# A change to a kernel

A Trainium2 kernel in raw Bass. Each change is traced through the code before it is run; then its result is given, and at the end why.

## The inputs

The reference program's inputs, by name, type and shape:

~~~text
L0_attn_x: float32 [4, 1024, 256]
L0_attn_W_qkv: float32 [256, 768]
L0_attn_b_qkv: float32 [768]
L0_attn_W_proj: float32 [256, 256]
L0_attn_b_proj: float32 [256]
L0_ffn_wqkv: float32 [2, 256, 1536]
L0_ffn_q_scale: float32 [2, 64]
L0_ffn_k_scale: float32 [2, 64]
L0_ffn_wo: float32 [2, 512, 256]
L0_ffn_ln_g: float32 [2, 256]
L0_ffn_ln_b: float32 [2, 256]
L0_ffn_w1: float32 [2, 256, 1364]
L0_ffn_b1: float32 [2, 1364]
L0_ffn_w2: float32 [2, 682, 256]
L0_ffn_b2: float32 [2, 256]
L1_attn_Wq: float32 [256, 256]
L1_attn_Wk: float32 [256, 256]
L1_attn_Wv: float32 [256, 256]
L1_attn_Wo: float32 [256, 256]
L1_attn_rel_emb: float32 [32, 16]
L1_ffn_weight: float32 [256, 256]
L1_ffn_bias: float32 [256]
L2_attn_W_in: float32 [256, 800]
L2_attn_conv_k: float32 [4, 1, 288]
L2_attn_theta: float32 [1, 1, 32, 8, 8]
L2_attn_decay_slopes: float32 [28]
L2_attn_anchor_slopes: float32 [4]
L2_attn_score_scale: float32 [32]
L2_attn_W_re: float32 [8, 8]
L2_attn_W_im: float32 [8, 8]
L2_attn_norm_scale: float32 [16]
L2_attn_W_out: float32 [256, 256]
L2_ffn_router_w: float32 [256, 16]
L2_ffn_wg_r: float32 [16, 256, 64]
L2_ffn_wu_r: float32 [16, 256, 64]
L2_ffn_wd_r: float32 [16, 64, 256]
L2_ffn_wg_s: float32 [2, 256, 128]
L2_ffn_wu_s: float32 [2, 256, 128]
L2_ffn_wd_s: float32 [2, 128, 256]
L3_attn_nu_log: float32 [128]
L3_attn_theta_log: float32 [128]
L3_attn_gamma_log: float32 [128]
L3_attn_B_re: float32 [128, 256]
L3_attn_B_im: float32 [128, 256]
L3_attn_C_re: float32 [256, 128]
L3_attn_C_im: float32 [256, 128]
L3_attn_D: float32 [256, 256]
L3_ffn_wqkv: float32 [2, 256, 1536]
L3_ffn_q_scale: float32 [2, 64]
L3_ffn_k_scale: float32 [2, 64]
L3_ffn_wo: float32 [2, 512, 256]
L3_ffn_ln_g: float32 [2, 256]
L3_ffn_ln_b: float32 [2, 256]
L3_ffn_w1: float32 [2, 256, 1364]
L3_ffn_b1: float32 [2, 1364]
L3_ffn_w2: float32 [2, 682, 256]
L3_ffn_b2: float32 [2, 256]
~~~

## The kernel

This version passes the check below. Parts that the changes do not touch are left out, as marked.

~~~python
from contextlib import ExitStack
import numpy as np
import concourse.bass as bass
from concourse import mybir
ALU = mybir.AluOpType
ACT = mybir.ActivationFunctionType
F32 = mybir.dt.float32
F16 = mybir.dt.float16
BF16 = mybir.dt.bfloat16
U32 = mybir.dt.uint32
I32 = mybir.dt.int32
AX_X = mybir.AxisListType.X
P = 128
B = 4
T = 1024
# ... lines 16 to 18 left out
NT = T // P
CH = 512
# ... lines 21 to 31 left out
class Pool_:
    def __init__(self, nc, ctx, stage):
        self.nc, self.ctx, self.stage, self.sems = nc, ctx, stage, []
        ctx.callback(self.release)
        self.sp_unread, self.dve_unread, self.pool_unread = (self.sem(n) for n in ("sp_unread", "dve_unread", "pool_unread"))
# ... lines 37 to 39 left out
    def sb(self, name, shape, dt=F32):
        return self.ctx.enter_context(self.nc.sbuf_tensor(f"{self.stage}_{name}", shape, dt))
    def ps(self, name, shape=(P, 512)):
        return self.ctx.enter_context(self.nc.psum_tensor(f"{self.stage}_{name}", list(shape), F32))
    def sem(self, name):
        s = self.nc.alloc_semaphore(f"{self.stage}_{name}")
        self.sems.append(s)
        return s
def apart(eng, unread):
    eng.sem_inc(unread, 1)
def pipelined(eng, count, steps, parts):
    def run(it, i):
        for lag, fn in parts:
            if i >= lag:
                if i - lag < steps:
                    fn(it, i - lag)
            elif it is not first:
                fn(it - 1, i - lag + steps)
    first = 0
    for i in range(steps):
        run(first, i)
    with eng.Fori(1, count) as it:
        for i in range(steps):
            run(it, i)
    for i in range(steps, steps + max(lag for lag, _ in parts)):
        run(count - 1, i)
# ... lines 66 to 69 left out
def make_identity(nc, g, ident, made):
    g.memset(ident[:], 0.0)
    g.drain()
    g.affine_select(out=ident[:], in_=ident[:], compare_op=ALU.not_equal, fill=1.0, base=0,
# ... lines 74 to 86 left out
class Tail:
    def __init__(self, nc, pl, out, res, base=None, bias=None, norm=True, y_ring=2, t_ring=2, tp=None, final=None):
        self.nc, self.pl, self.out, self.res, self.base, self.bias, self.norm = nc, pl, out, res, base, bias, norm
# ... lines 90 to 106 left out
        self.ident = pl.sb("ident", [P, P])
# ... lines 108 to 120 left out
    def load(self, sp, it, u):
        s = u % IN
        sp.wait_ge(self.z_done, it * NT + (u + 1))
        apart(sp, self.pl.sp_unread)
# ... lines 125 to 127 left out
    def constants(self, g):
        make_identity(self.nc, g, self.ident, self.ident_made)
# ... lines 130 to 178 left out
    def turn(self, t, it, u):
# ... lines 180 to 184 left out
        for kt in range(KT):
            ins = t.transpose(self.tp[u % self.t_ring][:, kt * P:(kt + 1) * P],
                              self.xn[:, u % LN, kt * P:(kt + 1) * P], self.ident[:])
# ... lines 188 to 195 left out
    def store(self, s, it, u):
# ... lines 197 to 204 left out
        s.activation(self.xt[:, sl, :], self.tp[u % self.t_ring][:, 0:C], ACT.Copy).then_inc(self.xt_done, 1)
# ... lines 206 to 213 left out
def stage_enter(nc, x, act0, acts):
    with ExitStack() as ctx:
        pl = Pool_(nc, ctx, "enter")
# ... lines 217 to 219 left out
        ident = pl.sb("ident", [P, P])
# ... lines 221 to 227 left out
        def _(sp):
# ... lines 229 to 236 left out
            with sp.Fori(0, B) as it:
                for u in range(NT):
                    sp.wait_ge(t_done, it * NT + (u + 1))
                    apart(sp, pl.sp_unread)
# ... lines 241 to 244 left out
        def _(g):
            g.memset(zero[:], 0.0).then_inc(zeroed, 1)
            make_identity(nc, g, ident, made)
        @block.tensor
        def _(t):
            t.sem_inc(t_done, IN)
            t.wait_ge(made, 1)
            with t.Fori(0, B) as it:
                for u in range(NT):
                    t.wait_ge(x_in[u % IN], it * (NT // IN * 16) + (u // IN + 1) * 16)
                    t.wait_ge(xt_done, it * NT + (u + 1))
                    for kt in range(KT):
                        ins = t.transpose(tp[u % 2][:, kt * P:(kt + 1) * P], xin[:, u % IN, kt * P:(kt + 1) * P], ident[:])
                    ins.then_inc(t_done, 1)
        @block.scalar
        def _(s):
# ... lines 261 to 263 left out
            with s.Fori(0, B) as it:
                for u in range(NT):
# ... lines 266 to 268 left out
                    s.activation(xt[:, si, :], tp[sl][:], ACT.Copy).then_inc(xt_done, 1)
# ... lines 270 to 274 left out
def stage_project(nc, name, src, width, w, out, res, base=None, bias=None, norm=True, act=ACT.Copy,
                  final=None):
    F = width // P
    with ExitStack() as ctx:
        pl = Pool_(nc, ctx, name)
# ... lines 280 to 289 left out
        def _(sp):
            sp.dma_start(w_sb[:], w.rearrange("(k p) n -> p k n", p=P)).then_inc(w_in, 16)
            tail.load_const(sp)
            with sp.Fori(0, B) as it:
                for u in range(NT):
                    s = u % IN
                    sp.wait_ge(a_turned, it * NT + (u + 1))
                    apart(sp, pl.sp_unread)
# ... lines 298 to 303 left out
        def _(t):
# ... lines 305 to 307 left out
            def turn_in(it, u):
# ... lines 309 to 311 left out
                for k in range(F):
                    ins = t.transpose(a_ps[s][:, k * P:(k + 1) * P], a_in[:, u % IN, k * P:(k + 1) * P], tail.ident[:])
# ... lines 314 to 321 left out
            pipelined(t, B, NT, ((0, turn_in), (1, product), (LN + 1, lambda it, u: tail.turn(t, it, u))))
        @block.scalar
        def _(s):
# ... lines 325 to 331 left out
            pipelined(s, B, NT, ((0, move_in), (LN + 1, lambda it, u: tail.store(s, it, u))))
            tail.finish(s)
        @block.vector
        def _(v):
            tail.prime_dve(v)
            combine = lambda it, u: tail.combine(v, it, u)
            pipelined(v, B, NT, ((0, combine),))
def stage_qkv(nc, name, act_in, wq, wk, wv, wqs, wks, bias, rope, q_s, k_s, v_s, scale):
    roped = rope is not None
    with ExitStack() as ctx:
        pl = Pool_(nc, ctx, name)
# ... lines 343 to 357 left out
        o_out = [pl.sem(f"o_out{i}") for i in range(2)]
# ... lines 359 to 370 left out
        def _(sp):
# ... lines 372 to 379 left out
            with sp.Fori(0, B) as it:
                for c in range(2):
                    sp.wait_ge(v_done, it * NT + (c * 4 + 4))
                    apart(sp, pl.sp_unread)
# ... lines 384 to 386 left out
        def _(t):
            t.sem_inc(v_done, NT)
            t.wait_ge(w_in, nw)
            with t.Fori(0, B) as it:
# ... lines 391 to 406 left out
        def split_high(v, s, it, c, j):
            v.drain()
            v.wait_ge(o_out[s], it * 192 + (c * 2 + j // 2 + 1) * 48)
# ... lines 410 to 413 left out
        def _(g):
            g.sem_inc(o_used, 2)
            with g.Fori(0, B) as it:
                for i in range(8):
                    s = i % 2
                    g.wait_ge(o_high, it * 8 + (i + 1))
                    apart(g, pl.pool_unread)
# ... lines 421 to 425 left out
        def _(v):
# ... lines 427 to 429 left out
            with v.Fori(0, B) as it:
# ... lines 431 to 456 left out
        def _(a):
            for i in range(2):
                a.sem_inc(o_out[i], 48)
                a.sem_inc(vo_out[i], 16)
            with a.Fori(0, B) as it:
                for c in range(2):
                    for j, (m, w) in enumerate(steps):
                        s, n = j % 2, it * 8 + (c * 4 + j)
                        a.wait_ge(o_used, n + 3)
                        for t0, nt, part in K_STACK if w else Q_STACK:
                            a.dma_start((k_s if w else q_s)[m * P:(m + 1) * P, t0:t0 + nt, bass.ds(it * T + c * CH, CH)],
                                        parts[:, s, part:part + 1, :].to_broadcast([P, nt, CH]) if w else
                                        parts[:, s, part:part + nt, :]).then_inc(o_out[s], 16)
# ... lines 470 to 473 left out
            for i in range(2):
                a.wait_ge(o_out[i], 48 + 192 * B)
                a.wait_ge(vo_out[i], 16 + 64 * B)
def stage_attention(nc, name, H, hd, ranges, window, q_s, k_s, v_s, o_s, scale=1.0):
    with ExitStack() as ctx:
        pl = Pool_(nc, ctx, name)
        EL = [(hh, bb) for hh in range(2) for bb in range(B)]
        NE = len(EL)
        R = 4
        ST = len(EL) * NT
        kn = [ranges[j % NT][1] - ranges[j % NT][0] for j in range(ST)]
        groups = [(j, g0, min(g0 + 4, kn[j])) for j in range(ST) for g0 in range(0, kn[j], 4)]
        G = len(groups)
        first = {j: [g for g in range(G) if groups[g][0] == j] for j in range(ST)}
        KW = max(kn) * P
        per_head = window.per_head
        narrow = hd <= 16
        K = TERMS * hd if narrow else hd
        VW = PARTS * hd if narrow else hd
        qk = pl.sb("qk", [K, 2, 2, T], BF16 if narrow else F32)
        V = pl.sb("V", [P, 2, NT, hd])
        V_parts = pl.sb("V_parts", [P, 2, PARTS, NT, hd], BF16)
        win = pl.sb("win", [P, 2 if per_head else 1, window.width])
        s_ps = [pl.ps(f"s{i}", (P, max(KW, 512))) for i in range(2)]
        S = pl.sb("S", [P, R, KW])
        E = pl.sb("E", [P, R, KW])
        pt = [pl.ps(f"pt{i}") for i in range(2)]
        PT_R = 8
        PT_high, PT_low = pl.sb("PT_high", [P, PT_R, 512], F16), pl.sb("PT_low", [P, PT_R, 512], F16)
        o_ps = [pl.ps(f"o{i}", (P, NT * VW)) for i in range(2)]
        nmax = pl.sb("nmax", [P, R])
        rsum = pl.sb("rsum", [P, 2, NT])
        rinv = pl.sb("rinv", [P, NT])
        O = pl.sb("O", [P, 2, NT, hd])
        ident = pl.sb("ident", [P, P])
# ... lines 509 to 511 left out
        s_done = pl.sem("s_done")
        masked = pl.sem("masked")
        exped = pl.sem("exped")
# ... lines 515 to 517 left out
        pv_done = pl.sem("pv_done")
# ... lines 519 to 521 left out
        o_out = [pl.sem(f"o_out{i}") for i in range(2)]
        block = ctx.enter_context(nc.Block())
        @block.sync
        def _(sp):
            with sp.Fori(0, H // 2) as it:
                for e, (hh, bb) in enumerate(EL):
                    s = e % 2
                    sp.wait_ge(o_done, it * NE + (e + 1))
                    apart(sp, pl.sp_unread)
                    row, col = it * (2 * hd) + hh * hd, bb * T
                    for i, x in enumerate((q_s, k_s)):
                        rows = (x.rearrange("f t c -> (f t) c")[bass.ds(row * TERMS, K), col:col + T] if narrow else
                                x[bass.ds(row, hd), col:col + T])
                        sp.dma_start(qk[:, s, i, :], rows).then_inc(head_in[s], 16)
                    sp.dma_start(V[:, s], v_s[col:col + T, bass.ds(row, hd)].rearrange("(t p) d -> p t d", p=P)
                                 ).then_inc(head_in[s], 16)
                    if per_head and bb == 0:
                        sp.wait_ge(o_done, it * NE + (e + 1))
                        apart(sp, pl.sp_unread)
                        window.load(sp, win[:, hh, :], it * 2 + hh).then_inc(win_in[hh], 16)
        @block.gpsimd
        def _(g):
            make_identity(nc, g, ident, ident_made)
            if not per_head:
                window.make(g, win[:, 0, :]).then_inc(win_made, 1)
            with g.Fori(0, H // 2) as it:
                for e in range(NE):
                    s = e % 2
                    g.wait_ge(head_in[s], it * (NE * 24) + (e // 2 + 1) * 48)
                    apart(g, pl.pool_unread)
                    for part in range(PARTS):
                        g.tensor_copy(V_parts[:, s, part], V[:, s])
                        g.drain()
                        if part < PARTS - 1:
                            g.tensor_tensor(V[:, s], V[:, s], V_parts[:, s, part], ALU.subtract)
# ... lines 557 to 559 left out
        def _(t):
            t.sem_inc(pt_done, G)
            t.sem_inc(pv_done, PT_R)
            t.sem_inc(o_done, 2)
            t.wait_ge(ident_made, 1)
            def scores(it, j):
# ... lines 566 to 568 left out
                t.wait_ge(masked, it * ST + (j + 1))
                k0, w = ranges[u][0] * P, kn[j] * P
                for c in range(0, w, 512):
                    d = min(c + 512, w)
                    ins = t.matmul(s_ps[j % 2][:, c:d], qk[:, s, 0, u * P:(u + 1) * P], qk[:, s, 1, k0 + c:k0 + d],
                                   start=True, stop=True)
                ins.then_inc(s_done, 1)
            def turn(it, j):
                t.wait_ge(exped, it * ST + (j + 1 + R))
                for g in first[j]:
                    _, b0, b1 = groups[g]
                    t.wait_ge(low_done, it * G + (g + 1))
                    for kb in range(b0, b1):
                        ins = t.transpose(pt[g % 2][:, (kb - b0) * P:(kb - b0 + 1) * P], E[:, j % R, kb * P:(kb + 1) * P], ident[:])
                    ins.then_inc(pt_done, 1)
            def values(it, j):
# ... lines 585 to 588 left out
                for g in first[j]:
                    _, b0, b1 = groups[g]
                    t.wait_ge(low_done, it * G + (g + 3))
                    for kb in range(b0, b1):
                        kt = ranges[u][0] + kb
                        for PT in (PT_high, PT_low):
                            lhsT = PT[:, g % PT_R, (kb - b0) * P:(kb - b0 + 1) * P]
                            start, stop = kb == 0 and PT is PT_high, kb == kn[j] - 1 and PT is PT_low
                            if narrow:
                                ins = t.matmul(o_ps[s][:, u * VW:(u + 1) * VW].rearrange("p (k d) -> p k d", k=PARTS), lhsT,
                                               V_parts[:, s, :, kt, :], start=start, stop=stop)
                                continue
                            for part in range(PARTS):
                                ins = t.matmul(o_ps[s][:, u * hd:(u + 1) * hd], lhsT, V_parts[:, s, part, kt, :],
                                               start=start and part == 0, stop=stop and part == PARTS - 1)
                    ins.then_inc(pv_done, 1)
                if u == NT - 1:
                    t.drain().then_inc(o_done, 1)
            pipelined(t, H // 2, ST, ((0, scores), (4, values), (2, turn)))
        def high_part(a, it, g):
# ... lines 609 to 611 left out
            a.wait_ge(pv_done, it * G + (g + 1))
            a.activation(PT_high[:, g % PT_R, 0:w], pt[g % 2][:, 0:w], ACT.Copy, scale=PSCALE).then_inc(high_done, 1)
# ... lines 614 to 620 left out
        def _(v):
            v.sem_inc(masked, 2)
# ... lines 623 to 626 left out
            def mask(it, j):
# ... lines 628 to 630 left out
                w, w0 = kn[j] * P, window.start(u)
                v.wait_ge(s_done, it * ST + (j + 1))
                v.wait_ge(exped, it * ST + (j + 1))
                apart(v, pl.dve_unread)
                v.tensor_tensor_reduce(out=S[:, j % R, 0:w], in0=s_ps[j % 2][:, 0:w],
                                       in1=win[:, hh if per_head else 0, w0:w0 + w], scale=-scale, scalar=BIG,
                                       op0=ALU.add, op1=ALU.min, accum_out=nmax[:, j % R:j % R + 1]).then_inc(masked, 1)
# ... lines 638 to 640 left out
            def divide(it, j):
# ... lines 642 to 645 left out
                v.wait_ge(exped, it * ST + (e * NT + NT + R))
                v.tensor_scalar(rinv[:], rsum[:, s, :], PSCALE, None, ALU.mult)
                v.drain()
                v.reciprocal(rinv[:], rinv[:])
                v.drain()
                v.wait_ge(o_done, it * NE + (e + 3))
                v.wait_ge(o_out[s], it * (NE * 8) + (e // 2 + 1) * 16)
                sums = o_ps[s][:].rearrange("p (t d) -> p t d", t=NT)
                if narrow:
                    v.tensor_reduce(out=O[:, s], in_=o_ps[s][:].rearrange("p (t k d) -> p t d k", t=NT, k=PARTS),
# ... lines 656 to 658 left out
                v.tensor_tensor(O[:, s], sums, rinv[:].unsqueeze(2).to_broadcast([P, NT, hd]),
                                ALU.mult).then_inc(o_used, 1)
                v.drain()
            pipelined(v, H // 2, ST, ((0, mask), (2, lows), (5, divide)))
        @block.scalar
        def _(a):
            a.sem_inc(exped, R)
            for i in range(2):
                a.sem_inc(o_out[i], 16)
            def exp(it, j):
                e, s, u = j // NT, j // NT % 2, j % NT
                w = kn[j] * P
                if u == 0:
                    a.wait_ge(o_used, it * NE + (e + 1))
                a.wait_ge(masked, it * ST + (j + 3))
                a.wait_ge(pt_done, it * G + (first[(j - R) % ST][-1] + 1 + (G if j >= R else 0)))
                a.activation(E[:, j % R, 0:w], S[:, j % R, 0:w], ACT.Exp, bias=nmax[:, j % R:j % R + 1],
                             scale=-1.0, accum_out=rsum[:, s, u:u + 1]).then_inc(exped, 1)
# ... lines 677 to 679 left out
            def store(it, j):
# ... lines 681 to 685 left out
                a.dma_start(o_s[bb * T:(bb + 1) * T, bass.ds(it * (2 * hd) + hh * hd, hd)
                                ].rearrange("(t p) d -> p t d", p=P), O[:, s]).then_inc(o_out[s], 16)
            pipelined(a, H // 2, ST, ((0, exp), (1, highs), (7, store)))
            for i in range(2):
                a.wait_ge(o_out[i], 16 + 16 * B * H // 2)
class CausalWindow:
    per_head = False
    width = T
    def start(self, u):
        return (NT - 1 - u) * P
    def make(self, g, win):
        g.memset(win, 0.0)
        g.drain()
        return g.affine_select(out=win, in_=win, compare_op=ALU.is_ge, fill=-1.0e9, base=T - P,
                               pattern=[[-1, T]], channel_multiplier=1)
class LocalWindow:
    per_head = False
    width = 2 * P
    def start(self, u):
        return P if u == 0 else 0
    def make(self, g, win):
        g.memset(win, 0.0)
        g.drain()
        g.affine_select(out=win, in_=win, compare_op=ALU.is_ge, fill=-1.0e30, base=P, pattern=[[-1, 2 * P]],
                        channel_multiplier=1)
        g.drain()
        return g.affine_select(out=win, in_=win, compare_op=ALU.is_ge, fill=-1.0e30, base=0, pattern=[[1, 2 * P]],
                               channel_multiplier=-1)
def stage_local_attention(nc, name, q_s, k_s, v_s, oT_s, scale):
    PAIRS, hd, R, PT_R = 4, 64, 4, 4
    ST = B * NT
    keys = [(max(u - 1, 0), u + 1) for u in range(NT)]
    kn = [keys[j % NT][1] - keys[j % NT][0] for j in range(ST)]
    window = LocalWindow()
    with ExitStack() as ctx:
        pl = Pool_(nc, ctx, name)
        qk = pl.sb("qk", [P, 2, 2, T])
        V = pl.sb("V", [P, 2, NT, P])
# ... lines 724 to 740 stand in the diff
            return j % 4 == 1
        def move_pt(eng, copy, it, j):
            n, w = it * ST + j, 2 * kn[j] * P
            eng.wait_ge(pt_done, n + 1 + R)
            eng.wait_ge(pv_done, n + 1 + 2 * NT - PT_R)
            copy(PT[:, j % PT_R, 0:w], pt[j % 2][:, 0:w]).then_inc(pt_moved, 1)
        @block.sync
        def _(sp):
            def load(it, b):
                s = b % 2
                sp.wait_ge(pv_done, it * ST + (b + 1) * NT)
                apart(sp, pl.sp_unread)
                for i, x in enumerate((q_s, k_s)):
                    sp.dma_start(qk[:, s, i, :], x[bass.ds(it * P, P), b * T:(b + 1) * T]).then_inc(head_in[s], 16)
                sp.dma_start(V[:, s], v_s[b * T:(b + 1) * T, bass.ds(it * P, P)].rearrange("(t p) d -> p t d", p=P)
# ... lines 756 to 762 stand in the diff
            pipelined(sp, PAIRS, B, ((0, load), (2, store)))
            for i in range(2):
                sp.wait_ge(o_out[i], 32 + 64 * PAIRS)
        @block.gpsimd
# ... lines 767 to 780 stand in the diff
            t.sem_inc(pv_done, 2 * NT)
            t.wait_ge(ident_made, 1)
            def scores(it, j):
                b, u, n = j // NT, j % NT, it * ST + j
                s = b % 2
                if u == 0:
                    t.wait_ge(head_in[s], it * 96 + (b // 2 + 1) * 48)
                t.wait_ge(masked, 2 * n + 2)
                k0, w = keys[u][0] * P, kn[j] * P
                for h in range(2):
                    f = slice(h * hd, (h + 1) * hd)
                    t.matmul(s_ps[j % 2][h][:, 0:w], qk[f, s, 0, u * P:(u + 1) * P], qk[f, s, 1, k0:k0 + w],
# ... lines 793 to 799 stand in the diff
                        c = (h * kn[j] + kb) * P
                        ins = t.transpose(pt[j % 2][:, c:c + P], E[:, j % R, h, kb * P:(kb + 1) * P], ident[:])
# ... lines 802 to 814 stand in the diff
        @block.vector
# ... lines 816 to 821 stand in the diff
                for h in range(2):
                    v.wait_ge(s_done, 2 * n + (h + 1))
                    v.wait_ge(exped, 2 * n + (h + 1))
                    apart(v, pl.dve_unread)
                    v.tensor_tensor_reduce(out=S[:, j % R, h, 0:w], in0=s_ps[j % 2][h][:, 0:w], in1=win[:, w0:w0 + w],
# ... lines 827 to 834 stand in the diff
            pipelined(v, PAIRS, ST, ((0, mask), (1, invert), (3, move)))
        @block.scalar
# ... lines 837 to 847 stand in the diff
                                 scale=-1.0, accum_out=rsum[:, j % R, h:h + 1]).then_inc(exped, 1)
            def move(it, j):
# ... lines 850 to 862 stand in the diff
    NC = B * T // CH
    with ExitStack() as ctx:
        pl = Pool_(nc, ctx, name)
        w_sb = pl.sb("w", [P, KO, C])
        oT = pl.sb("oT", [P, 2, KO, CH])
        rs = pl.sb("rs", [P, 2, 4, C])
        z = pl.sb("z", [P, 2, 4, C])
        y = [pl.ps(f"y{i}", (P, C)) for i in range(4)]
        w_in = pl.sem("w_in")
        o_in, r_in, z_out = ([pl.sem(f"{n}{i}") for i in range(2)] for n in ("o_in", "r_in", "z_out"))
        y_done, z_done = pl.sem("y_done"), pl.sem("z_done")
        block = ctx.enter_context(nc.Block())
        @block.sync
        def _(sp):
            sp.dma_start(w_sb[:], w.rearrange("(k p) n -> p k n", p=P)).then_inc(w_in, 16)
            with sp.Fori(0, B) as it:
                for c in range(2):
                    sp.wait_ge(z_done, it * NT + (c * 4 + 4))
                    apart(sp, pl.sp_unread)
                    sp.dma_start(oT[:, c], oT_s.rearrange("(k p) t -> p k t", p=P)[:, :, bass.ds(it * T + c * CH, CH)]
                                 ).then_inc(o_in[c], 16)
                    sp.dma_start(rs[:, c], rows_of(res, it, c * CH, CH).rearrange("(q p) c -> p q c", p=P)
                                 ).then_inc(r_in[c], 16)
        @block.tensor
        def _(t):
            t.wait_ge(w_in, 16)
            with t.Fori(0, B) as it:
                for u in range(NT):
                    c, q = u // 4, u % 4
                    if q == 0:
                        t.wait_ge(o_in[c], it * 16 + 16)
                    t.wait_ge(z_done, it * NT + (u + 1 + 4))
                    for k in range(KO):
                        ins = t.matmul(y[q][:], oT[:, c, k, q * P:(q + 1) * P], w_sb[:, k, :], start=k == 0, stop=k == KO - 1)
                    ins.then_inc(y_done, 1)
        @block.vector
        def _(v):
            v.sem_inc(z_done, NT)
            with v.Fori(0, B) as it:
# ... lines 902 to 909 left out
        def _(a):
            for i in range(2):
                a.sem_inc(z_out[i], 16)
            with a.Fori(0, B) as it:
# ... lines 914 to 927 left out
def stage_bias_windows(nc, rel_emb, onehot, line, skewed):
# ... lines 929 to 931 left out
    with ExitStack() as ctx:
        pl = Pool_(nc, ctx, "bias")
# ... lines 934 to 950 left out
        def _(sp):
# ... lines 952 to 956 left out
            with sp.Fori(0, H // 2) as it:
                for s in range(2):
                    sp.wait_ge(turned, it * 2 + (s + 1))
                    apart(sp, pl.sp_unread)
# ... lines 961 to 963 left out
        def _(t):
# ... lines 965 to 971 left out
            with t.Fori(0, H // 2) as it:
# ... lines 973 to 979 left out
        def _(v):
# ... lines 981 to 983 left out
            with v.Fori(0, H // 2) as it:
# ... lines 985 to 989 left out
        def _(a):
            for i in range(2):
                a.sem_inc(win_out[i], 16)
            with a.Fori(0, H // 2) as it:
# ... lines 994 to 998 left out
def stage_qkv_rotary(nc, name, act_in, w, q_scale, k_scale, rot, q_s, k_s, v_s):
    H, hd = 8, 64
    W = H * hd
    with ExitStack() as ctx:
        pl = Pool_(nc, ctx, name)
        w_sb = pl.sb("w", [P, KT, 3 * W])
        rt = pl.sb("rt", [P, NT, 4, hd])
        sc = pl.sb("sc", [P, 4, hd])
# ... lines 1007 to 1012 left out
        ident = pl.sb("ident", [P, P])
# ... lines 1014 to 1033 left out
        def _(sp):
            sp.dma_start(w_sb[:], w.rearrange("(k p) n -> p k n", p=P)).then_inc(w_in, 16)
            sp.dma_start(rt[:], rot.rearrange("(t p) a d -> p t a d", p=P)).then_inc(w_in, 16)
            for a, x in enumerate((q_scale, k_scale)):
                sp.dma_start(sc[:, 2 * a, :], x.partition_broadcast(P)).then_inc(w_in, 16)
                for half in range(2):
                    sp.dma_start(sc[:, 2 * a + 1, half * (hd // 2):(half + 1) * (hd // 2)],
                                 x[(1 - half) * (hd // 2):(2 - half) * (hd // 2)].partition_broadcast(P)).then_inc(w_in, 16)
            with sp.Fori(0, B) as it:
                for c in range(2):
                    sp.wait_ge(v_done, it * NT + (c * 4 + 4))
                    apart(sp, pl.sp_unread)
# ... lines 1046 to 1048 left out
        def _(g):
            make_identity(nc, g, ident, made)
            g.sem_inc(qn_done, 2)
            with g.Fori(0, B) as it:
                for u in range(NT):
# ... lines 1054 to 1058 left out
                    g.tensor_tensor(qn[:, s, :].rearrange("p (h d) -> p h d", h=2 * H),
                                    t1[:, s, :].rearrange("p (h d) -> p h d", h=2 * H),
                                    rn[:, s, :].unsqueeze(2).to_broadcast([P, 2 * H, hd]), ALU.mult).then_inc(qn_done, 1)
        @block.tensor
        def _(t):
# ... lines 1064 to 1082 left out
            def turn(it, m):
                t.wait_ge(qn_done, it * NT + (m + 3))
                for o in range(2):
                    t.wait_ge(qo_done, it * (2 * NT) + (2 * m + o + 1))
                    for j in range(4):
                        ins = t.transpose(tr_ps[o][:, j * P:(j + 1) * P],
                                          qn[:, m % 2, o * W + j * P:o * W + (j + 1) * P], ident[:])
                    ins.then_inc(turned, 1)
            pipelined(t, B, NT, ((0, products), (LAG, turn)))
        @block.scalar
        def _(a):
# ... lines 1094 to 1103 left out
            def values(it, u):
# ... lines 1105 to 1107 left out
                a.activation(vo[:, s, :], v_ps[s][:], ACT.Copy).then_inc(vo_done, 1)
                a.wait_ge(vo_done, n + 3)
                a.dma_start(v_s[bass.ds(it * T + u * P, P), :], vo[:, s, :]).then_inc(vo_out[s], 16)
            def turned_out(it, m):
                for o in range(2):
# ... lines 1113 to 1115 left out
                    a.activation(qo[:, o, :], tr_ps[o][:], ACT.Copy).then_inc(qo_done, 1)
# ... lines 1117 to 1119 left out
            pipelined(a, B, NT, ((0, squares), (0, values), (LAG, turned_out)))
# ... lines 1121 to 1124 left out
        def _(v):
# ... lines 1126 to 1128 left out
            v.tensor_tensor(rt[:], rt[:], sc[:].unsqueeze(1).to_broadcast([P, NT, 4, hd]), ALU.mult)
            v.drain()
            heads = lambda a: a.rearrange("p (o h d) -> p o h d", o=2, h=H)
            with v.Fori(0, B) as it:
                for u in range(NT):
# ... lines 1134 to 1138 left out
                    apart(v, pl.dve_unread)
                    x, table = heads(qk_ps[s][:]), rt[:, u].rearrange("p (o a) d -> p o a d", a=2)
                    v.tensor_tensor(heads(t1[:, s, :]), x, table[:, :, 0, :].unsqueeze(2).to_broadcast([P, 2, H, hd]), ALU.mult)
                    hh = hd // 2
                    for d in range(2):
                        ins = v.tensor_tensor(heads(t2[:, s, :])[:, :, :, d * hh:(d + 1) * hh], x[:, :, :, (1 - d) * hh:(2 - d) * hh],
                                              table[:, :, 1, d * hh:(d + 1) * hh].unsqueeze(2).to_broadcast([P, 2, H, hh]), ALU.mult)
# ... lines 1146 to 1149 left out
def stage_gated_ffn(nc, name, act_in, ln_g, ln_b, w1, b1, w2, b2, out, base=None, final=None):
# ... lines 1151 to 1153 left out
    with ExitStack() as ctx:
        pl = Pool_(nc, ctx, name)
# ... lines 1156 to 1176 left out
        def batches(eng, batch):
            with eng.Fori(0, B - 1) as it:
# ... lines 1179 to 1181 left out
        def _(sp):
# ... lines 1183 to 1186 left out
            def rows_in(it, c):
                for q in range(4):
                    u = c * 4 + q
                    sp.wait_ge(hn_done, it * NT + (u + 1))
                    apart(sp, pl.sp_unread)
# ... lines 1192 to 1250 left out
        def _(t):
# ... lines 1252 to 1254 left out
            def turn(it, c):
                if final is None:
                    t.wait_ge(tail.xt_done, it * NT + 2)
                for q in range(4):
# ... lines 1259 to 1261 left out
                    for kt in range(KT):
                        ins = t.transpose(h_ps[q % 2][:, kt * P:(kt + 1) * P], hn[:, q, kt * P:(kt + 1) * P], tail.ident[:])
# ... lines 1264 to 1329 left out
class MxQuantiser:
    def __init__(self, nc, pl, width):
        self.width, self.n = width, width // 32
        sb = lambda name, w: pl.sb("mx_" + name, [P, w])
        self.mx, self.s, self.r = sb("mx", self.n), sb("s", self.n), sb("r", self.n)
        self.y, self.st, self.u, self.q, self.d = (sb(n, width) for n in ("y", "st", "u", "q", "d"))
    def run(self, v, out, x):
# ... lines 1337 to 1339 left out
        wide = lambda a: a.unsqueeze(2).to_broadcast([P, nb, 32])
# ... lines 1341 to 1347 left out
        v.reciprocal(r, s)
# ... lines 1349 to 1368 left out
def stage_mx_project(nc, name, src, w, out, res, bias):
    F, G = C // P, 4
    with ExitStack() as ctx:
        pl = Pool_(nc, ctx, name)
# ... lines 1373 to 1383 left out
        def _(sp):
            sp.dma_start(w_raw[:], w.rearrange("(k p) n -> p k n", p=P)).then_inc(w_in, 16)
            tail.load_const(sp)
            with sp.Fori(0, B) as it:
                for c in range(2):
                    sp.wait_ge(aq_done, it * 2 + (c + 1))
                    apart(sp, pl.sp_unread)
# ... lines 1391 to 1397 left out
        def _(t):
# ... lines 1399 to 1401 left out
            for o in range(F):
                for i in range(F):
                    ins = t.transpose(a_ps[o][:, i * P:(i + 1) * P], w_q[:, o, i * P:(i + 1) * P], tail.ident[:])
                ins.then_inc(w_turned, 1)
            t.wait_ge(wT_done, F)
            def turn_in(it, u):
# ... lines 1408 to 1410 left out
                for k in range(F):
                    ins = t.transpose(a_ps[u % 2][:, k * P:(k + 1) * P], aq[:, u // G, u % G, k * P:(k + 1) * P], tail.ident[:])
# ... lines 1413 to 1420 left out
            pipelined(t, B, NT, ((0, turn_in), (1, product), (LN + 1, lambda it, u: tail.turn(t, it, u))))
        @block.scalar
        def _(s):
            s.sem_inc(aT_done, 2)
            tail.prime_act(s)
            for o in range(F):
                s.wait_ge(w_turned, o + 1)
                s.activation(w_sb[:, :, o * P:(o + 1) * P], a_ps[o][:].rearrange("p (i o) -> p i o", i=F),
                             ACT.Copy).then_inc(wT_done, 1)
            def move_in(it, u):
# ... lines 1431 to 1433 left out
                s.activation(aT[:, u % 2, :], a_ps[u % 2][:], ACT.Copy).then_inc(aT_done, 1)
            pipelined(s, B, NT, ((0, move_in), (LN + 1, lambda it, u: tail.store(s, it, u))))
            tail.finish(s)
        @block.vector
        def _(v):
# ... lines 1439 to 1451 left out
            pipelined(v, B, 2, ((0, quantise), (1, combine)))
# ... lines 1453 to 1456 left out
def stage_state_inputs(nc, act_in, w_in_, conv, slopes, score_scale, dist, mix, rec):
    ZC = C + K
    QC = KQ * HM * 2
    with ExitStack() as ctx:
        pl = Pool_(nc, ctx, "state_in")
# ... lines 1462 to 1475 left out
        upto, after = pl.sb("upto", [P, P]), pl.sb("after", [P, P])
# ... lines 1477 to 1493 left out
        def _(sp):
# ... lines 1495 to 1500 left out
            with sp.Fori(0, B) as it:
                for c in range(2):
                    sp.wait_ge(zq_done, it * NT + (c * 4 + 4))
                    apart(sp, pl.sp_unread)
# ... lines 1505 to 1516 left out
        def _(t):
# ... lines 1518 to 1541 left out
            pipelined(t, B, NT, ((0, products), (1, running)))
        @block.vector
        def _(v):
# ... lines 1545 to 1553 left out
            for i in range(2):
                for q in range(KQ):
                    v.tensor_copy(am[:, i, q], ab[:, i, :].unsqueeze(2).to_broadcast([P, SH, SM]))
# ... lines 1557 to 1562 left out
            v.reciprocal(s2[:], s1[:])
# ... lines 1564 to 1578 left out
            v.tensor_tensor(tw[:], tw[:], acc[:].unsqueeze(1).to_broadcast([P, NT, K]), ALU.mult)
# ... lines 1580 to 1599 left out
            def weights(it, u):
# ... lines 1601 to 1604 left out
                v.reciprocal(r[:, s, :, 3 * P + 16:], den[:].rearrange("p (g k) -> p g k", g=2)).then_inc(rec_done, 1)
                v.drain()
            pipelined(v, B, NT, ((0, scores), (1, weights)))
        @block.scalar
        def _(a):
# ... lines 1610 to 1614 left out
            def decayed(it, u):
# ... lines 1616 to 1618 left out
                a.activation(r[:, s, :, 0:P], z_ps[s][:, 0:C].rearrange("p (g e) -> p g e", g=2), ACT.Copy).then_inc(kv_done, 1)
# ... lines 1620 to 1629 left out
            pipelined(a, B, NT, ((0, decayed), (1, store)))
            for i in range(2):
                a.wait_ge(rec_out[i], 16 + 16 * B * NT // 2)
def stage_state_scan(nc, rec, theta, y_s):
    W = 16 * HM
    ST = 2 * NT
    with ExitStack() as ctx:
        pl = Pool_(nc, ctx, "scan")
        th = pl.sb("th", [P, 2 * W])
        R = 8
        r = pl.sb("r", [P, R, REC])
# ... lines 1641 to 1647 left out
        upto, after = pl.sb("upto", [P, P]), pl.sb("after", [P, P])
# ... lines 1649 to 1651 left out
        r_in = [pl.sem(f"r_in{i}") for i in range(R)]
# ... lines 1653 to 1666 left out
        def _(sp):
            sp.dma_start(th[:], theta.partition_broadcast(P)).then_inc(th_in, 16)
            with sp.Fori(0, B) as it:
                for j in range(ST):
                    g, u = j // NT, j % NT
                    sp.wait_ge(y_done, it * ST + (j + 1))
                    apart(sp, pl.sp_unread)
                    sp.dma_start(r[:, j % R, :], rec[bass.ds(it * T + u * P, P), g * REC:(g + 1) * REC]).then_inc(r_in[j % R], 16)
        @block.gpsimd
        def _(g):
# ... lines 1677 to 1692 left out
            def weigh(it, m):
                g.wait_ge(trig_done, it * ST + (m + 3))
                g.wait_ge(c_done[0], it * ST + (m + 1))
                g.tensor_tensor(X[:, m % 4, 0, :].rearrange("p (k e) -> p k e", k=16),
                                cs[:, m % 2, :].rearrange("p (k e) -> p k e", k=16),
                                r[:, m % R, 3 * P:3 * P + 16].unsqueeze(2).to_broadcast([P, 16, HM]), ALU.mult
# ... lines 1699 to 1702 left out
            pipelined(g, B, ST, ((1, weigh), (0, fraction), (2, add)))
        @block.tensor
        def _(t):
# ... lines 1706 to 1708 left out
            with t.Fori(0, B) as it:
# ... lines 1710 to 1722 left out
        def _(a):
# ... lines 1724 to 1737 left out
            def store(it, m):
                a.wait_ge(y_done, it * ST + (m + 1 + R))
                a.dma_start(y_s[bass.ds(it * T + (m % NT) * P, P), (m // NT) * P:(m // NT + 1) * P],
                            y[:, m % 2, :]).then_inc(y_out[m % 2], 16)
            pipelined(a, B, ST, ((0, trig), (3, store)))
# ... lines 1743 to 1745 left out
        def _(v):
# ... lines 1747 to 1749 left out
            v.sem_inc(y_done, R)
# ... lines 1751 to 1753 left out
            def phase(it, j):
                n, g = it * ST + j, j // NT
                v.wait_ge(r_in[j % R], it * (ST // R * 16) + (j // R + 1) * 16)
                v.wait_ge(f_done, n + 1)
                v.tensor_tensor(khm(ph[:, j % 2, :]), khm(th[:, g * W:(g + 1) * W]),
                                r[:, j % R, 0:P].rearrange("p (k h) -> p k h", k=16).unsqueeze(3).to_broadcast([P, 16, SH, SM]),
# ... lines 1760 to 1762 left out
            def weigh(it, j):
                v.wait_ge(trig_done, it * ST + (j + 3))
                v.wait_ge(c_done[1], it * ST + (j + 1))
                v.tensor_tensor(X[:, j % 4, 1, :].rearrange("p (k e) -> p k e", k=16),
                                sn[:, j % 2, :].rearrange("p (k e) -> p k e", k=16),
                                r[:, j % R, 3 * P:3 * P + 16].unsqueeze(2).to_broadcast([P, 16, HM]), ALU.mult
                                ).then_inc(x_done[1], 1)
            def read(it, j):
                n = it * ST + j
                v.wait_ge(sum_done, n + 1)
                for i, dst in enumerate((pr, pi)):
                    v.wait_ge(c_done[i], n + 4)
                    q = r[:, j % R, (1 + i) * P:(2 + i) * P].rearrange("p (q e) -> p q e", q=2).unsqueeze(2).to_broadcast([P, 2, 8, HM])
                    v.tensor_tensor(dst[:, j % 2, :].rearrange("p (q r e) -> p q r e", q=2, r=8),
                                    cum[i][:].rearrange("p (q r e) -> p q r e", q=2, r=8), q, ALU.mult).then_inc(c_used[i], 1)
            def reduce(it, j):
# ... lines 1779 to 1782 left out
                v.tensor_tensor(y[:, j % 2, :].rearrange("p (k h) -> p k h", k=16), ys[:, j % 2, :].rearrange("p (k h) -> p k h", k=16),
                                r[:, j % R, 3 * P + 16:].unsqueeze(2).to_broadcast([P, 16, SH]), ALU.mult).then_inc(y_done, 1)
            pipelined(v, B, ST, ((0, phase), (1, weigh), (2, read), (3, reduce)))
def stage_experts(nc, act_in, router, wg, wu, wd, out):
    NE, NR, NJ = 16, 8, 10
    W = NJ * P
    with ExitStack() as ctx:
        pl = Pool_(nc, ctx, "moe")
# ... lines 1791 to 1817 left out
        def _(sp):
# ... lines 1819 to 1821 left out
            with sp.Fori(0, B) as it:
                for c in range(2):
                    sp.wait_ge(tail.y_done, it * NT + (c * 4 + 4))
                    apart(sp, pl.sp_unread)
# ... lines 1826 to 1841 left out
        def _(t):
# ... lines 1843 to 1845 left out
            def up(it, c):
# ... lines 1847 to 1856 left out
                for k, j in enumerate(order):
                    n = it * (2 * NJ) + (c * NJ + k)
                    if k == 2:
                        t.wait_ge(comb_done, nc_ + 1)
                        for q in range(4):
                            ins = t.transpose(m_ps[0:NE, q * P:(q + 1) * P], comb[:, q, :], tail.ident[:])
# ... lines 1863 to 1887 left out
            pipelined(t, B, 2, ((0, up), (0, ready), (1, turn), (0, down)))
        @block.scalar
        def _(a):
            tail.prime_act(a)
            a.sem_inc(combT_done, 1)
            def up(it, c):
# ... lines 1894 to 1896 left out
                for k, j in enumerate(order):
                    n = it * (2 * NJ) + (c * NJ + k)
                    if k == 2:
                        a.wait_ge(comb_turned, nc_ + 1)
                        a.activation(combT[:], m_ps[0:NE, :], ACT.Copy).then_inc(combT_done, 1)
# ... lines 1902 to 1907 left out
            pipelined(a, B, 2, ((0, up), (1, store)))
            tail.finish(a)
        @block.vector
        def _(v):
# ... lines 1912 to 1914 left out
            wide = lambda a: a.unsqueeze(2).to_broadcast([P, 4, NE])
            def route(it, c):
# ... lines 1917 to 1925 left out
                v.reciprocal(rs[:], sm[:])
# ... lines 1927 to 1939 left out
                v.reciprocal(rs[:], sm[:])
# ... lines 1941 to 1949 left out
            with v.Fori(0, B) as it:
# ... lines 1951 to 1989 left out
def stage_recurrence(nc, act_in, logs, bre, bim, cre, cim, d, out):
    with ExitStack() as ctx:
        pl = Pool_(nc, ctx, "lru")
# ... lines 1993 to 2016 left out
        def _(sp):
# ... lines 2018 to 2023 left out
            with sp.Fori(0, B) as it:
                for c in range(2):
                    sp.wait_ge(tail.y_done, it * NT + (c * 4 + 4))
                    apart(sp, pl.sp_unread)
# ... lines 2028 to 2032 left out
        def _(q):
# ... lines 2034 to 2036 left out
            with q.Fori(0, B) as it:
# ... lines 2038 to 2049 left out
        def _(t):
# ... lines 2051 to 2072 left out
            pipelined(t, B, 2, ((0, inputs), (2, turn), (1, outputs)))
        @block.scalar
        def _(a):
# ... lines 2076 to 2079 left out
            with a.Fori(0, B) as it:
# ... lines 2081 to 2084 left out
        def _(v):
# ... lines 2086 to 2133 left out
            def states(it, c):
# ... lines 2135 to 2146 left out
                for i in range(2):
                    ins = v.tensor_tensor_scan(g[:, c, i, :], ex[:, 0:1].to_broadcast([P, CH]), dr[:, i, :],
# ... lines 2149 to 2154 left out
            pipelined(v, B, 2, ((0, states), (1, combine)))
# ... lines 2156 to 2158 left out
        return nc.dram_tensor(name, shape, F32, kind="Internal").ap()
# ... lines 2160 to 2212 left out
def _layout(a):
# ... lines 2214 to 2232 left out
    hd = 64
    half = np.arange(0, hd, 2, dtype=np.float32)
    t = np.arange(T, dtype=np.float32)
    fr = t[:, None] * (np.float32(1.0) / np.float32(10000.0) ** (half / np.float32(hd))).astype(np.float32)[None]
    fr = np.concatenate([fr, fr], -1).astype(np.float32)
    base = ((half + np.float32(0.4 * hd)) / np.float32(1.4 * hd)).astype(np.float32)
# ... lines 2239 to 2276 left out
    ins = {n: nc.dram_tensor(f"in_{n}", v.shape, mybir.dt.from_np(v.dtype), kind="ExternalInput").ap()
           for n, v in arrays.items()}
# ... lines 2279 to 2282 left out
~~~

## The check

Each version is built for the chip and then run in the instruction-level simulator with its race detector on. The run must end, and the outputs must be finite and agree with the reference within bounds. A version can fail by a data race, a semaphore race, a deadlock, NaN or inf, wrong values, a read of memory that it has not written, or a refusal by the build. The simulator fills memory that was never written with NaN and refuses most reads of bytes that still belong to an earlier tile. The race detector takes semaphore waits and drains, with what follows from them, as order. Queue order serves between TensorE's matmuls and transposes, except in the row-tile case below; on another engine it does not order a compute instruction's write after an earlier compute instruction's read, whatever the distance. It also counts as data races, when nothing orders them, two engines on one PSUM bank and 32-partition quadrant, reads included; two matmuls from different row tiles of one tiling mode into one bank and quadrant; and two Pool instructions in which different Q7 cores both read or both write the same 16 partitions, the cores being counted from each operand's start partition. A wait on an engine's compute instruction covers its earlier compute instructions. Most reads of SBUF or PSUM bytes last written under another tensor's name are refused, padding included.

## Change 1, to the kernel above

~~~diff
--- before.py
+++ after.py
@@ -724,17 +724,17 @@
         win = pl.sb("win", [P, window.width])
         S, E = pl.sb("S", [P, R, 2, 2 * P]), pl.sb("E", [P, R, 2, 2 * P])
         PT = pl.sb("PT", [P, PT_R, 512])
-        OT = pl.sb("OT", [P, 2, T])
-        nmax, rsum, rinv = pl.sb("nmax", [P, R, 2]), pl.sb("rsum", [P, R, 2]), pl.sb("rinv", [P, R, 2])
+        OT, raw = pl.sb("OT", [P, 2, T]), pl.sb("raw", [P, 4, 2, 2 * P])
+        nmax, rsum, rinv = pl.sb("nmax", [P, R, 2]), pl.sb("rsum", [P, R, 2]), pl.sb("rinv", [P, NT, 2, hd])
         ident = pl.sb("ident", [P, P])
         s_ps = [[pl.ps(f"s{i}{h}") for h in range(2)] for i in range(2)]
         pt = [pl.ps(f"pt{i}") for i in range(2)]
         o_ps = [pl.ps(f"o{i}") for i in range(2)]
         ident_made, win_made = pl.sem("ident_made"), pl.sem("win_made")
         head_in = [pl.sem(f"head_in{i}") for i in range(2)]
-        s_done, masked, exped, inverted, normed = (pl.sem(n) for n in ("s_done", "masked", "exped", "inverted", "normed"))
+        s_done, masked, exped, inverted = (pl.sem(n) for n in ("s_done", "masked", "exped", "inverted"))
         pt_done, pt_moved = pl.sem("pt_done"), pl.sem("pt_moved")
-        pv_done, o_moved = pl.sem("pv_done"), pl.sem("o_moved")
+        pv_done, o_moved, o_scaled = (pl.sem(n) for n in ("pv_done", "o_moved", "o_scaled"))
         o_out = [pl.sem(f"o_out{i}") for i in range(2)]
         block = ctx.enter_context(nc.Block())
         def by_act(j):
@@ -756,7 +756,7 @@
                              ).then_inc(head_in[s], 16)
             def store(it, b):
                 for half in range(2):
-                    sp.wait_ge(o_moved, it * (2 * B) + (b * 2 + half + 3))
+                    sp.wait_ge(o_scaled, it * (ST // 2) + (b * 4 + half * 2 + 2 + 4))
                     cols = slice(half * CH, (half + 1) * CH)
                     sp.dma_start(oT_s[bass.ds(it * P, P), b * T + half * CH:b * T + (half + 1) * CH], OT[:, b % 2, cols]
                                  ).then_inc(o_out[b % 2], 16)
@@ -767,14 +767,18 @@
         def _(g):
             make_identity(nc, g, ident, ident_made)
             window.make(g, win[:]).then_inc(win_made, 1)
+            g.sem_inc(o_scaled, 4)
+            for i in range(2):
+                g.sem_inc(o_out[i], 32)
             with g.Fori(0, PAIRS) as it:
-                for j in range(ST):
-                    g.wait_ge(inverted, it * ST + (j + 1))
+                for m in range(ST // 2):
+                    b, q = m // 4, m % 4
+                    g.wait_ge(o_moved, it * (ST // 2) + (m + 3))
+                    if q == 0:
+                        g.wait_ge(o_out[b % 2], it * 64 + (b // 2 + 1) * 32)
                     apart(g, pl.pool_unread)
-                    for h in range(2):
-                        e = E[:, j % R, h, 0:kn[j] * P]
-                        ins = g.tensor_scalar(e, e, rinv[:, j % R, h:h + 1], None, ALU.mult)
-                    ins.then_inc(normed, 1)
+                    g.tensor_tensor(OT[:, b % 2, q * 2 * P:(q + 1) * 2 * P], raw[:, q, 0, :], raw[:, q, 1, :],
+                                    ALU.mult).then_inc(o_scaled, 1)
         @block.tensor
         def _(t):
             t.sem_inc(pt_done, R)
@@ -793,7 +797,7 @@
                              start=True, stop=True).then_inc(s_done, 1)
             def turn(it, j):
                 n = it * ST + j
-                t.wait_ge(normed, n + 1)
+                t.wait_ge(exped, 2 * n + (2 + 2 * R))
                 t.wait_ge(pt_moved, n + 1)
                 for h in range(2):
                     for kb in range(kn[j]):
@@ -802,13 +806,16 @@
                 ins.then_inc(pt_done, 1)
             def values(it, j):
                 b, u, n = j // NT, j % NT, it * ST + j
-                if u % 4 == 0:
-                    t.wait_ge(o_moved, it * (2 * B) + (j // 4 + 1))
+                o = o_ps[j // 2 % 2][:].rearrange("p (x j q) -> p x j q", x=2, j=2)[:, :, j % 2, :]
+                if u % 2 == 0:
+                    t.wait_ge(o_moved, it * (ST // 2) + (j // 2 + 1))
+                t.wait_ge(inverted, n + 1 + R)
+                t.matmul(o[:, 1, :], rinv[:, u].rearrange("p h d -> p (h d)"), ident[:], start=True, stop=True)
                 t.wait_ge(pt_moved, n + 3)
                 for kb in range(kn[j]):
                     for h in range(2):
                         f, c = slice(h * hd, (h + 1) * hd), (h * kn[j] + kb) * P
-                        ins = t.matmul(o_ps[j // 4 % 2][f, u % 4 * P:(u % 4 + 1) * P], V[:, b % 2, keys[u][0] + kb, f],
+                        ins = t.matmul(o[f, 0, :], V[:, b % 2, keys[u][0] + kb, f],
                                        PT[:, j % PT_R, c:c + P], start=kb == 0, stop=kb == kn[j] - 1)
                 ins.then_inc(pv_done, 1)
             pipelined(t, PAIRS, ST, ((0, scores), (4, values), (3, turn)))
@@ -816,6 +823,7 @@
         def _(v):
             v.sem_inc(masked, 4)
             v.sem_inc(pt_moved, 2)
+            v.sem_inc(inverted, R)
             v.wait_ge(win_made, 1)
             def mask(it, j):
                 n, w, w0 = it * ST + j, kn[j] * P, window.start(j % NT)
@@ -827,8 +835,10 @@
                                            scale=-scale, scalar=BIG, op0=ALU.add, op1=ALU.min,
                                            accum_out=nmax[:, j % R, h:h + 1]).then_inc(masked, 1)
             def invert(it, j):
-                v.wait_ge(exped, 2 * (it * ST + j) + (2 + 2 * R))
-                v.reciprocal(rinv[:, j % R, :], rsum[:, j % R, :]).then_inc(inverted, 1)
+                n = it * ST + j
+                v.wait_ge(exped, 2 * n + (2 + 2 * R))
+                v.wait_ge(pv_done, n + 1 + NT)
+                v.reciprocal(rinv[:, j % NT], rsum[:, j % R, :].unsqueeze(2).to_broadcast([P, 2, hd])).then_inc(inverted, 1)
             def move(it, j):
                 if not by_act(j):
                     move_pt(v, v.tensor_copy, it, j)
@@ -837,11 +847,10 @@
         def _(a):
             a.sem_inc(exped, 2 * R)
             a.sem_inc(o_moved, 2)
-            for i in range(2):
-                a.sem_inc(o_out[i], 32)
             def exp(it, j):
                 n, w = it * ST + j, kn[j] * P
                 a.wait_ge(pt_done, n + 1)
+                a.wait_ge(inverted, n + 1)
                 for h in range(2):
                     a.wait_ge(masked, 2 * n + (h + 5))
                     a.activation(E[:, j % R, h, 0:w], S[:, j % R, h, 0:w], ACT.Exp, bias=nmax[:, j % R, h:h + 1],
@@ -850,13 +859,11 @@
                 if by_act(j):
                     move_pt(a, lambda out, in_: a.activation(out, in_, ACT.Copy), it, j)
             def move_o(it, j):
-                if j % 4 < 3:
+                if j % 2 == 0:
                     return
-                b, half, n = j // NT, j // 4 % 2, it * ST + j
-                a.wait_ge(pv_done, n + 1 + 2 * NT)
-                if half == 0:
-                    a.wait_ge(o_out[b % 2], it * 64 + (b // 2 + 1) * 32)
-                a.activation(OT[:, b % 2, half * CH:(half + 1) * CH], o_ps[half][:], ACT.Copy).then_inc(o_moved, 1)
+                a.wait_ge(pv_done, it * ST + (j + 1 + 2 * NT))
+                a.wait_ge(o_scaled, it * (ST // 2) + (j // 2 + 1))
+                a.activation(raw[:, j // 2 % 4].rearrange("p x q -> p (x q)"), o_ps[j // 2 % 2][:], ACT.Copy).then_inc(o_moved, 1)
             pipelined(a, PAIRS, ST, ((0, exp), (3, move), (5, move_o)))
 def stage_local_out(nc, name, oT_s, w, out, res):
     KO, R = 4, 3
~~~

### Trace

1. Hunks, in order.
 - Allocation: `raw` [P,4,2,256] added, `rinv` becomes [P,NT,2,hd], semaphore `normed` goes, `o_scaled` comes.
 - `store` on sync waits `o_scaled`.
 - gpsimd stops scaling E. It now primes `o_scaled` and `o_out`, and multiplies two halves of `raw` into OT.
 - `turn` waits `exped`.
 - `values` uses an o bank per pair of j, with an extra matmul of `rinv` against `ident`.
 - DVE primes `inverted` with R and spreads the reciprocal over hd.
 - ACT: `exp` waits `inverted`; `move_o` runs on odd j, into `raw`.

2. Shapes and space. ST = 32, NT = 8, R = 4, so each iteration has 16 pairs. `raw` costs 8192 B per partition and `rinv` 4096 B. With qk 16384, V, S, E, PT and OT at 8192 each, the sum is near 72 KiB, far below the limit. PSUM is still 4 + 2 + 2 = 8 banks.

3. Layout in the o bank. `"p (x j q) -> p x j q", x=2, j=2` gives q = 128. For even j, x=0 is columns 0:128 and x=1 is 256:384. For odd j they are 128:256 and 384:512. All 512 columns are written by the time an odd j ends. ACT copies them flat into `raw[:, m%4]`, so x=0 holds values of two tiles and x=1 the reciprocals. The product goes to OT columns q*256 to (q+1)*256, which are the tokens of tiles 2q and 2q+1. For m = 5: b = 1, q = 1, tiles u = 2, 3, columns 256:512. That agrees.

4. Does the extra matmul give the right factor? `lhsT` is [token, (h d)] and `ident` the moving operand, so the output row h*64+d, column token is rinv[token, h]. The value rows `f` are h*64+d also. Row sums come from the same unnormalised exponentials that E now keeps, so dividing after the product is the same arithmetic up to rounding. Both operands are fp32 in SBUF and the output is 128 columns in one bank: legal.

5. Accumulation bits. Could `start=True` of the reciprocal matmul spoil an open group? It is issued before the value group of its own j and after the last matmul of the previous j. By the Trainium skill's page on PSUM, such a start clears bits, not data, over the bank and the written quadrants. The even tile's finished data stays. Then kb=0, h=0 clears quadrants 0-1 and kb=0, h=1 clears quadrants 2-3; kb=1 without start finds its own quadrants' bits set and adds. No group loses a bit between its two matmuls. The reciprocal columns are never accumulated on again.

6. Row tiles. `rinv[:, u]`, V and PT all span 128 partitions from 0, so every writer of an o bank uses the full row range; queue order serves. The scores with 64-row operands write `s_ps[..][h]`, other banks.

7. `rinv` slots. `invert` writes slot j%8 after `pv_done >= n+1+NT`. The prime is 16, so this means n-7 values finished, through n-8, the last user of the slot. That user's reciprocal matmul precedes the matmul with the increment, and matmuls complete in order. Reader: `inverted >= n+1+R` with prime 4 means inverts through n. n = 0 asks for 5; the first invert makes 5.

8. `rsum` slots. Formerly the chain invert, normalise, turn protected them. Now `turn` no longer waits on the inverse. Is the overwrite by `exp(n)` covered? `a.wait_ge(inverted, n + 1)` means inverts through n-4, slot n%4. n = 4 asks for 5, invert(0). Covered. The invert itself waits `exped >= 2n+10`, both heads of n after the prime 8.

9. E slots. ACT writes, PE reads after `exped >= 2n+2+2R`, both heads; ACT rewrites after `pt_done >= n+1`, turns through n-4. Pool no longer touches E, so nothing stale remains there.

10. o banks. Values of pair m wait `o_moved >= m+1` with prime 2: moves through m-2, the same bank. The wait stands at even u, ahead of the reciprocal matmul. ACT reads after `pv_done >= n+1+16`, values through odd n. At m = 2 (j = 4) the count asked is 3, move 0. The next iteration continues since 16 pairs is even. No PE write meets an ACT read in one bank.

11. `raw`. ACT writes pair m after `o_scaled >= m+1`, prime 4: products through m-4, same slot. Pool reads after `o_moved >= m+3`: moves through m. Middle, it=1, m=0: 19 asked, 2+17 given. Correct.

12. OT. Pool at q = 0 waits `o_out[b%2] >= it*64+(b//2+1)*32`. b=0, it=0: its own prime of 32 meets it. b=2: 64, so both halves of batch 0 have fully landed, and batch 2's stores cannot yet be issued. it=1, b=0: 96 = 32+64. Store of half 0, b=0 asks `o_scaled` 6: pairs 0 and 1, columns 0:512. Last, it=3, b=3, half=1: 48+12+2+2+4 = 68 = 4+64. The final 32+256 is met. Only Pool raises `o_scaled`, and each partial wait on `o_out` demands every increment possible by then.

13. `pt_moved` has two incrementing engines. Does the new order let a later move stand in for an earlier one? `turn(j+1)` is still issued after `values(j)`, whose wait needs moves through j, so move(j+1) cannot precede that. Moving `turn` to `exped` leaves this alone.

14. Deadlock. PE step i runs scores(i), values(i-4), turn(i-3). values(i-4) needs invert(i-4), DVE step i-3, and move(i-4), step i-1. exp(i) needs invert(i-4), DVE step i-3, and turn(i-4), PE step i-1. invert(j) in DVE step j+1 needs exp(j) of ACT step j and values(j-8). move_o(j) in ACT step j+5 needs values(j), PE step j+4, and Pool's pair m-4. Pool at batch b+2 needs store(b), which sync issues after load(b+2); that load needs values of batch b only. Store(b) needs batch b's pairs, whose last move is at ACT step 8b+12, using batch b+1, already loaded. Every edge points back.

15. Legality. Pool's `tensor_tensor` has SBUF operands only, all from partition 0, so the Q7 cores keep their own partitions. The reciprocal takes [P,2] broadcast to [P,2,64], equal to its output shape. Priming of `o_out` left ACT and no ACT wait on it remains.

16. Weighing. No fault was found. The riskiest new access is the rewrite of `rsum` once `turn` bypasses the inverse; `a.wait_ge(inverted, n + 1)` closes it. Next is the start flag in a shared bank, closed by its place ahead of the value group. The forecast is that the version passes.

Verdict before the run: it passes the check (chance of passing: 90 in 100).

### Result

The version passed the check. It also gave the right result on a Trainium2 chip.

## Why change 1 passed

A near version failed with a data race:

~~~text
PsumBankConflict: PSUM bank conflict (core 0): DVE READ(B0att_s00) and the earlier PE WRITE(B0att_s00) both use PSUM bank 0, partitions 0-31, and nothing orders them: the earlier instruction is PE instruction #8589 and engine DVE is only synchronized with PE instructions through #8587.
Prior Instruction I-10019 :  PE Matmult wait:S[B0att_inverted]>=5 out=[dt.float32@B0att_s00_set+256:[[512, 128], [1, 128]]] in=[dt.float32@B0att_ident_set:[[128, 128], [1, 128]], dt.float32@B0att_rinv_set:[[1024, 128], [1, 128]]] start_tensor_calc=True stop_tensor_calc=True tile_size=(128, 128) tile_position=(0, 0) 
[cut]
~~~

From that version to this one (the hunks that bear on the fault; 5 others are left out):

~~~diff
--- before.py
+++ after.py
@@ -739,8 +739,5 @@
         block = ctx.enter_context(nc.Block())
         def by_act(j):
-            return j % 2 == 1
-        def spread(j):
-            half, q = j // 4 % 2, j % 4
-            return s_ps[q // 2][half][:, (2 + q % 2) * P:(3 + q % 2) * P]
+            return j % 4 == 1
         def move_pt(eng, copy, it, j):
             n, w = it * ST + j, 2 * kn[j] * P
@@ -798,14 +807,14 @@
             def values(it, j):
                 b, u, n = j // NT, j % NT, it * ST + j
-                if u % 4 == 0:
-                    t.wait_ge(o_moved, it * (2 * B) + (j // 4 + 1))
-                    t.wait_ge(o_scaled, it * (2 * B) + (j // 4 + 1))
+                o = o_ps[j // 2 % 2][:].rearrange("p (x j q) -> p x j q", x=2, j=2)[:, :, j % 2, :]
+                if u % 2 == 0:
+                    t.wait_ge(o_moved, it * (ST // 2) + (j // 2 + 1))
                 t.wait_ge(inverted, n + 1 + R)
-                t.matmul(spread(j), rinv[:, u].rearrange("p h d -> p (h d)"), ident[:], start=True, stop=True)
+                t.matmul(o[:, 1, :], rinv[:, u].rearrange("p h d -> p (h d)"), ident[:], start=True, stop=True)
                 t.wait_ge(pt_moved, n + 3)
                 for kb in range(kn[j]):
                     for h in range(2):
                         f, c = slice(h * hd, (h + 1) * hd), (h * kn[j] + kb) * P
-                        ins = t.matmul(o_ps[j // 4 % 2][f, u % 4 * P:(u % 4 + 1) * P], V[:, b % 2, keys[u][0] + kb, f],
+                        ins = t.matmul(o[f, 0, :], V[:, b % 2, keys[u][0] + kb, f],
                                        PT[:, j % PT_R, c:c + P], start=kb == 0, stop=kb == kn[j] - 1)
                 ins.then_inc(pv_done, 1)
@@ -865,10 +860,9 @@
                     move_pt(a, lambda out, in_: a.activation(out, in_, ACT.Copy), it, j)
             def move_o(it, j):
-                if j % 4 < 3:
+                if j % 2 == 0:
                     return
-                b, half, n = j // NT, j // 4 % 2, it * ST + j
-                a.wait_ge(pv_done, n + 1 + 2 * NT)
-                a.wait_ge(o_scaled, it * (2 * B) + (j // 4 + 1))
-                a.activation(raw[:, half, :], o_ps[half][:], ACT.Copy).then_inc(o_moved, 1)
+                a.wait_ge(pv_done, it * ST + (j + 1 + 2 * NT))
+                a.wait_ge(o_scaled, it * (ST // 2) + (j // 2 + 1))
+                a.activation(raw[:, j // 2 % 4].rearrange("p x q -> p (x q)"), o_ps[j // 2 % 2][:], ACT.Copy).then_inc(o_moved, 1)
             pipelined(a, PAIRS, ST, ((0, exp), (3, move), (5, move_o)))
 def stage_local_out(nc, name, oT_s, w, out, res):
~~~

The riskiest write is the added reciprocal matmul. PE now writes 128 more PSUM columns for every j, and every reader of that bank on another engine must be ordered against the write.

Here the target is `o[:, 1, :]`, in `o_ps[j // 2 % 2]`. Only ACT reads that bank, in `move_o`. `t.wait_ge(o_moved, it * (ST // 2) + (j // 2 + 1))` comes first; with the prime of 2 it means moves through pair m-2, the bank's last reader. ACT's next read waits for `pv_done` of the odd j, which covers both reciprocal matmuls.

The near version wrote to `spread(j)`, columns 256 and up of the score banks. For j = 0 that is `s_ps[0][0]` from column 256, matching `B0att_s00_set+256` and `inverted>=5`. In PE step 4 it follows the two matmuls of `scores(4)`. The DVE read is likely `mask(4)`, head 0, whose only direct wait on PE is for its own score matmul. That fits "only synchronized with PE instructions through #8587" against the write #8589.

Disjoint columns do not help. The PSUM page and the check both count a bank and 32-partition quadrant as one place. The near version on a chip: not run.

The trace in hindsight. The forecast was right. Step 10 decided it: it pairs `o_moved` and `pv_done` with the o banks and leaves no PE write beside an ACT read. Step 6 places the score matmuls in other banks.

Step 2 is false in "the sum is near 72 KiB": the listed buffers with `raw` and `rinv` make 69632 B, and with `win`, `ident`, `nmax` and `rsum` 71232 B, about 69.6 KiB. The limit is far off either way. The other counts hold when recomputed, among them 19 in step 11, 68 and 288 in step 12, and ACT step 8b+12 in step 14.

No step rested on left-out lines. The pass agrees with the start-flag reasoning of step 5, and the chip run also gave the right result.

To carry over. When a change adds a matmul into spare columns of a PSUM bank, list every other engine that reads or writes any column of that bank and find the wait that orders each one against the new write, since disjoint columns in one bank and quadrant still conflict.
